# A change to a kernel

A Trainium2 kernel in raw Bass. Each change is traced through the code before it is run; then its result is given, and at the end why.

## The inputs

From the reference program:

~~~python
kernel_name = 'mk_flamingo_gated_d1_seqx_r2_8a8de3'
~~~

The reference program's inputs, by name, type and shape:

~~~text
x: float32 [8, 224, 2048]
ctx_1024: float32 [8, 750, 512]
mask_SxS2_ff0: float32 [224, 750]
g_xattn: float32 [1]
g_ffn: float32 [1]
L0_ffn_Wq: float32 [64, 2048]
L0_ffn_Wr: float32 [48, 64]
L0_ffn_aux_keys: float32 [512, 64]
L0_ffn_aux_values: float32 [512, 2048]
L0_ffn_Wvd: float32 [128, 2048]
L0_ffn_Wvu: float32 [2048, 128]
L0_ffn_Wu1: float32 [512, 2048]
L0_ffn_bu1: float32 [512]
L0_ffn_Wu2: float32 [1, 512]
L0_ffn_bu2: float32 [1]
L0_ffn_gate_w1: float32 []
L0_ffn_gate_bias: float32 []
L0_ffn_log_rel: float32 [512]
~~~

## The kernel

This version passes the check below. Parts that the changes do not touch are left out, as marked.

~~~python
from contextlib import ExitStack
import concourse.bass as bass
from concourse import mybir
ALU = mybir.AluOpType
ACT = mybir.ActivationFunctionType
AX = mybir.AxisListType
F32 = mybir.dt.float32
BF16 = mybir.dt.bfloat16
BATCH, SEQ, HID = 8, 224, 2048
CTX, CDIM = 750, 512
HEADS, KV = 32, 8
REP = HEADS // KV
D = HID // HEADS
GW = REP * D
TOP = 128
REST = SEQ - TOP
QUAD = TOP // REP
NB = REST // QUAD
NCH = 6
CW = 768
LAST = CTX - 5 * 128
MAIN = 512
MID = CTX - MAIN
GROUPS = BATCH * KV
PAIRS = GROUPS // 2
UNITS = REP + NB
NU = GROUPS * UNITS
EPS = 1e-5
BOT, RDIM, NSLOT, TOPK, VB, F1 = 64, 48, 512, 8, 128, HID // 4
KC = HID // 128
ROWS = BATCH * SEQ
TILES = ROWS // 128
B_TILES = TILES - BATCH
TAU_LOW, TAU_HIGH, EARLY_EXIT = 0.5, 2.0, 0.05
STAGE_SLOTS = 3
STATS_AT = {3: (0, 1), 4: (1, 1), 5: (1, 3), 6: (2, 1), 7: (2, 3), 8: (3, 1), 9: (3, 2), 10: (3, 3), 11: (4, 1), 12: (4, 2), 13: (4, 3)}
EARLY = 3
EARLY_AT = GROUPS - 1 - 4 * EARLY
LOG_STEP = 5
FINISH = {7: (0, 1), 8: (2, 3), 9: (4, 5), 10: (6, 7), 11: (8, 9), 12: (10,), 13: (11,), 14: (12, 13)}
GATES = (range(0, 6), range(6, 8), range(8, 10), range(10, 11), range(11, 12), range(12, 13))
ONE_EXP_CAP = 80.0
EULER = 2.718281828459045
RING = 3
def high(ap):
    return ap.bitcast(BF16)[..., 1::2]
def chunk_rows(c):
    return LAST if c == NCH - 1 else 128
def evac_on_dve(n):
    return n % UNITS in (1, 5)
def evacs_before(n, on_dve):
    whole, part = divmod(n, UNITS)
    return sum(whole + (1 if m < part else 0) for m in range(UNITS) if evac_on_dve(m) == on_dve)
def flamingo_block(nc, x_top, x_rest, k_t, v_rows, mask, g_x, av_t, wvd_t, w1_t, wq_t, wr, wr_rows_in, keys_t, log_rel, rel, b1, w2, wvu_t,
                   scalars, spill, out):
    with ExitStack() as ctx:
        def sb(name, shape, dt=F32):
            return ctx.enter_context(nc.sbuf_tensor(name, shape, dt))
        def pb(name, shape):
            return ctx.enter_context(nc.psum_tensor(name, shape, F32))
        def sem(name):
            return ctx.enter_context(nc.semaphore(name))
        ident = sb("ident", [128, 128])
        ones = sb("ones", [128, 128])
        tanh_gx = sb("tanh_gx", [128, 1])
        stats_top = sb("stats_top", [128, 4, 6])
        stats_rest = sb("stats_rest", [128, NB, 6])
        gathered = sb("gathered", [QUAD, NB, REP, 6])
        mv_rest = sb("mv_rest", [QUAD, NB, 2])
        quad = sb("quad", [128, 128])
        own_mv = sb("own_mv", [128, NB, 2])
        own_dev = sb("own_dev", [128, NB])
        own_sq = sb("own_sq", [128, NB])
        own_sum = sb("own_sum", [128, NB])
        ln_mv = sb("ln_mv", [128, 1 + NB, 2])
        ln_ve = sb("ln_ve", [128, 1 + NB])
        ln_half = sb("ln_half", [128, 1 + NB])
        ln_minus = sb("ln_minus", [128, 1 + NB])
        ln_neg = sb("ln_neg", [128, 1 + NB])
        ln_scale = sb("ln_scale", [128, 1 + NB])
        ln_bias = sb("ln_bias", [128, 1 + NB])
        neg_max = sb("neg_max", [128, 4, 1])
        r_den = sb("r_den", [128, UNITS])
        wr_t = sb("wr_t", [BOT, RDIM])
        wr_rows = sb("wr_rows", [RDIM, BOT])
        scal = sb("scal", [128, 4])
        tanh_gf = sb("tanh_gf", [128, 1])
        bn2 = sb("bn2", [128, 4, 6])
        mv_all = sb("mv_all", [128, TILES, 2])
        rstd_all = sb("rstd_all", [128, TILES])
        eps_col = sb("eps_col", [128, TILES])
        half_col = sb("half_col", [128, TILES])
        minus_one = sb("minus_one", [128, TILES])
        euler = sb("euler", [128, TILES])
        top8 = sb("top8", [128, 8])
        last_col = sb("last_col", [128, 8])
        neg_top = sb("neg_top", [128, 1])
        wsum_all = sb("wsum_all", [128, TILES])
        learned = sb("learned", [128, TILES])
        log_var = sb("log_var", [128, TILES])
        log_sum = sb("log_sum", [128, 1])
        log_mean = sb("log_mean", [128, 1])
        log_inv = sb("log_inv", [128, 1])
        norm_var = sb("norm_var", [128, TILES])
        base_scale = sb("base_scale", [128, TILES])
        base_bias = sb("base_bias", [128, TILES])
        aux_scale = sb("aux_scale", [128, TILES])
        scal_neg = sb("scal_neg", [128, 4])
        ga = sb("ga", [128, TILES])
        gb = sb("gb", [128, TILES])
        KEEP = BATCH * HID + KC * F1 + KC * F1 // 2 + 2 * KC * BOT + 2 * NSLOT
        SHARED = 23368
        arena = sb("arena", [128, KEEP + SHARED])
        used = {"keep": 0, "attention": KEEP, "ffn": KEEP}
        def carve(phase, shape, dt=F32):
            words = 1
            for n in shape[1:]:
                words *= n
            words = words * (2 if dt == BF16 else 4) // 4
            at = used[phase]
            used[phase] = at + words
            assert used[phase] <= (KEEP if phase == "keep" else KEEP + SHARED), (phase, used[phase])
            ap = arena[0:shape[0], at:at + words]
            ap = ap.bitcast(BF16) if dt == BF16 else ap
            if len(shape) == 3:
                ap = ap.rearrange("p (a b) -> p a b", a=shape[1])
            elif len(shape) == 4:
                ap = ap.rearrange("p (a b c) -> p a b c", a=shape[1], b=shape[2])
            elif len(shape) == 5:
                ap = ap.rearrange("p (a b c d) -> p a b c d", a=shape[1], b=shape[2], c=shape[3])
            return ap
        xa = carve("keep", [128, BATCH, HID])
        w1_raw = carve("keep", [128, KC, F1])
        w1_lo = carve("keep", [128, KC, F1], BF16)
        wq_cat = carve("keep", [128, KC, 2 * BOT], BF16)
        keys_raw = carve("keep", [128, NSLOT])
        rk_aug = carve("keep", [128, NSLOT])
        wq_at = used["keep"]
        wq_raw = carve("keep", [128, KC, BOT])
        keys_hi = sb("keys_hi", [128, NSLOT], BF16)
        keys_lo = sb("keys_lo", [128, NSLOT], BF16)
        wvu_lo = arena[:, wq_at:wq_at + HID // 2].bitcast(BF16)
        mask_sb = carve("attention", [128, 1 + NB, CTX])
        s_sb = carve("attention", [128, RING, CW])
        p_sb = carve("attention", [128, RING, CW])
        p_lo = carve("attention", [128, RING, CW], BF16)
        xn_top = carve("attention", [128, 2, 2 * GW])
        xn_rest = carve("attention", [128, NB, KV * D])
        k_raw = carve("attention", [128, 2, CTX])
        k_lo = carve("attention", [128, 2, CTX], BF16)
        v_raw = carve("attention", [128, 2, NCH, D])
        v_hi = carve("attention", [128, 2, NCH, D + 1], BF16)
        v_lo = carve("attention", [128, 2, NCH, D], BF16)
        q_t = carve("attention", [128, 2, 2, UNITS, 128], BF16)
        xb = carve("attention", [128, 3, NB, KV * D])
        h_rows = carve("ffn", [128, 2, 512])
        h_hi = carve("ffn", [128, 4, 4, 128], BF16)
        h_lo = carve("ffn", [128, 4, 4, 128], BF16)
        stage_at = used["ffn"] + 3 * HID
        x2b = carve("ffn", [128, B_TILES, HID])
        slots = arena[:, stage_at:stage_at + STAGE_SLOTS * (2 * NSLOT + 2 * VB)].rearrange("p (s n) -> p s n", s=STAGE_SLOTS)
        av_stage = slots[:, :, 0:2 * NSLOT].rearrange("p s (k n) -> p s k n", k=2)
        wvd_stage = slots[:, :, 2 * NSLOT:2 * NSLOT + 2 * VB].rearrange("p s (k n) -> p s k n", k=2)
        v2 = carve("ffn", [128, 4, VB])
        b1_rows = carve("ffn", [128, F1])
        w2_rows = carve("ffn", [128, F1])
        w_rows = carve("ffn", [128, NSLOT])
        w_t = carve("ffn", [128, 4, 128])
        z_cat = carve("ffn", [128, TILES, 2, 128], BF16)
        carve("ffn", [128, 264])
        q_aug = carve("ffn", [128, 128])
        q_cat = carve("ffn", [128, 128], BF16)
        rel_rows = carve("ffn", [128, NSLOT])
        q_tmp = carve("ffn", [64, 128])
        g_rows = carve("ffn", [128, F1])
        wvu = carve("ffn", [128, HID])
        psum = pb("psum", [128, 8, 512])
        flat_ps = psum[:, :, :].rearrange("p b n -> p (b n)")
        mix_ps = psum[:, 6:8, :]
        def score_at(n):
            return 0 if n % 2 == 0 else 2 * 512 - MID
        def score_cols(n, main):
            if n % 2 == 0:
                return slice(0, MAIN) if main else slice(MAIN, CTX)
            return slice(MID, CTX) if main else slice(0, MID)
        def turned_at(n):
            return 3 * 512 + n % 2 * CW
        def main_chunks(n):
            return range(0, 4) if n % 2 == 0 else range(2, NCH)
        def mid_chunks(n):
            return range(4, NCH) if n % 2 == 0 else range(0, 2)
        consts_set = sem("consts_set")
        ident_ready = sem("ident_ready")
        pads_zero = sem("pads_zero")
        v_ones_set = sem("v_ones_set")
        gx_loaded = sem("gx_loaded")
        gx_tanh = sem("gx_tanh")
        mask_loaded = sem("mask_loaded")
        mask_rest_loaded = sem("mask_rest_loaded")
        quad_set = sem("quad_set")
        own_merged = sem("own_merged")
        own_averaged = sem("own_averaged")
        own_step = sem("own_step")
        own_spread = sem("own_spread")
        rest_joined = sem("rest_joined")
        rest_widened = sem("rest_widened")
        top_loaded = [sem(f"top_loaded{b}") for b in range(BATCH)]
        rest_loaded = [sem(f"rest_loaded{i}") for i in range(3)]
        top_summed = sem("top_summed")
        rest_summed = sem("rest_summed")
        rest_gathered = sem("rest_gathered")
        rest_merged = sem("rest_merged")
        rest_spread = sem("rest_spread")
        top_merged = sem("top_merged")
        ln_ve_done = sem("ln_ve_done")
        ln_scale_done = sem("ln_scale_done")
        ln_done = sem("ln_done")
        top_normed = sem("top_normed")
        rest_normed = sem("rest_normed")
        spilled = [sem(f"spilled{i}") for i in range(3)]
        k_loaded = [sem("k_loaded0"), sem("k_loaded1")]
        v_loaded = [sem("v_loaded0"), sem("v_loaded1")]
        k_split = sem("k_split")
        v_hi_done = sem("v_hi_done")
        v_split = sem("v_split")
        q_turned = sem("q_turned")
        q_hi_done = sem("q_hi_done")
        q_split = sem("q_split")
        scored = sem("scored")
        maxed = sem("maxed")
        exped = sem("exped")
        turned = sem("turned")
        evac_a = sem("evac_a")
        evac_v = sem("evac_v")
        p_split = sem("p_split")
        valued = sem("valued")
# ... lines 237 to 248 left out
        small_loaded = sem("small_loaded")
        x2_loaded = [sem(f"x2_loaded{i}") for i in range(B_TILES)]
        v2_loaded = [sem(f"v2_loaded{i}") for i in range(STAGE_SLOTS)]
        v2_ready = sem("v2_ready")
# ... lines 253 to 261 left out
        bn2_done = sem("bn2_done")
        mv2_done = sem("mv2_done")
        rstd2_done = sem("rstd2_done")
        h_staged = sem("h_staged")
# ... lines 266 to 305 left out
        def place(k):
            window, m = divmod(k, UNITS)
            return window, m
        def turned_slot(n):
            u, m = n // UNITS % 2, n % UNITS
            if m < REP:
                return m % 2, (0 if u == 0 else 5) + m // 2
            return u, 2 + (m - REP)
        def turn_range(window):
            return range(0, 4) if window % 2 == 0 else range(4, 7)
        FIRST_TURNS = (range(0, 2), range(2, 5), range(5, 7))
        FIRST_BANK = (1, 0, 1)
        def queries_before(pair):
            return 4 * pair + 2 if pair else 0
        def evac_wait(eng, n):
            if evac_on_dve(n):
                eng.wait_ge(evac_v, evacs_before(n + 1, True))
            else:
                eng.wait_ge(evac_a, evacs_before(n + 1, False))
        def rows_of(t):
            return xa[:, t, :] if t < BATCH else x2b[:, t - BATCH, :]
        def finish_part(t, i):
            tiles = FINISH.get(t, ())
            if len(tiles) == 1:
                return (tiles[0], i // 2) if i % 2 == 0 else None
            return (tiles[i // 4], i % 4) if tiles else None
        ORDER = [u for t in sorted(FINISH) for u in FINISH[t]]
        def parts_before(u, n):
            return 4 * ORDER.index(u) + n
        TAIL_BANKS = {(TILES - 2, 0): 7, (TILES - 2, 1): 0, (TILES - 2, 2): 1, (TILES - 2, 3): 3,
                      (TILES - 1, 0): 4, (TILES - 1, 1): 5, (TILES - 1, 2): 2, (TILES - 1, 3): 7}
        def aux_ps(u, n):
            return psum[:, TAIL_BANKS.get((u, n), 7), :]
        FIRST = -2 * UNITS
        TO_CLOSE = 2
        @block.sync
        def _(sp):
            def load_rest(b):
                sp.dma_start(xb[:, b % 3], x_rest[b]).then_inc(rest_loaded[b % 3], 16)
            def load_top(b):
                sp.dma_start(xa[:, b, :], x_top[b]).then_inc(top_loaded[b], 16)
            def load_k(g):
                for part in range(2):
                    sp.dma_start(k_raw[D * part:D * part + D, g % 2, :], k_t[g]).then_inc(k_loaded[g % 2], 16)
            def load_v(g):
                sp.dma_start(v_raw[:, g % 2], v_rows[g].rearrange("p (c d) -> p c d", c=NCH)).then_inc(v_loaded[g % 2], 16)
            def gather_rest(b):
                sp.wait_ge(rest_summed, b + 1)
                for r in range(REP):
                    sp.dma_start(gathered[:, :, r, :], stats_rest[QUAD * r:QUAD * r + QUAD]).then_inc(rest_gathered, 16)
            def spread_rest(b):
                sp.wait_ge(rest_merged, b)
                for r in range(REP):
                    sp.dma_start(ln_mv[QUAD * r:QUAD * r + QUAD, 1:1 + NB, :], mv_rest[:]).then_inc(rest_spread, 16)
            def spill_rest(b):
                sp.wait_ge(x_added, KV * (b + 1))
                for r in range(REP):
                    for j in range(NB):
                        at = b * REST + j * QUAD
                        sp.dma_start(spill[at:at + QUAD].rearrange("i (g r d) -> i g r d", g=KV, r=REP)[:, :, r, :],
                                     xb[QUAD * r:QUAD * r + QUAD, b % 3, j].rearrange("i (g d) -> i g d", g=KV)).then_inc(spilled[b % 3], 16)
            load_top(0)
# ... lines 368 to 402 left out
            def load_piece(i):
                slot = i % STAGE_SLOTS
                sp.dma_start(av_stage[:, slot], av_t[i]).then_inc(v2_loaded[slot], 16)
                sp.dma_start(wvd_stage[:, slot], wvd_t[i]).then_inc(v2_loaded[slot], 16)
# ... lines 407 to 417 left out
            for i in range(STAGE_SLOTS, KC // 2):
                sp.wait_ge(v2_piece, i - STAGE_SLOTS + 1)
                load_piece(i)
                if i - STAGE_SLOTS in (0, 2, 4):
                    u = (i - STAGE_SLOTS) // 2
                    sp.dma_start(x2b[:, u, :], spill[128 * u:128 * u + 128]).then_inc(x2_loaded[u], 16)
            sp.wait_ge(v2_piece, KC // 2)
            for i in range(3, B_TILES):
                sp.dma_start(x2b[:, i, :], spill[128 * i:128 * i + 128]).then_inc(x2_loaded[i], 16)
            for u in ORDER[:-2]:
                sp.wait_ge(y_added, parts_before(u, 4))
# ... lines 429 to 435 left out
        def _(pool):
# ... lines 437 to 454 left out
            def root(i, cols):
                if i == 0:
                    pool.wait_ge(top_merged, 1)
                elif i == 1:
                    pool.wait_ge(rest_joined, 1)
                else:
                    pool.wait_ge(rest_spread, 16 * REP * (i - 1))
                    pool.wait_ge(top_merged, i)
                pool.tensor_scalar(ln_ve[:, cols], ln_mv[:, cols, 1], EPS, float(D), ALU.add, ALU.mult).then_inc(ln_ve_done, 1)
            def factors(i, cols):
                pool.wait_ge(ln_ve_done, i + 1)
                if i >= 2:
                    pool.wait_ge(top_normed, 4 * (i - 1))
                    pool.wait_ge(rest_normed, NB * (i - 1))
                pool.tensor_tensor(ln_scale[:, cols], ln_ve[:, cols], ln_half[:, cols], ALU.pow).then_inc(ln_scale_done, 1)
                pool.wait_ge(ln_scale_done, 2 * i + 1)
                pool.tensor_tensor(ln_neg[:, cols], ln_mv[:, cols, 0], ln_scale[:, cols], ALU.mult).then_inc(ln_scale_done, 1)
                pool.wait_ge(ln_scale_done, 2 * i + 2)
                pool.tensor_tensor(ln_bias[:, cols], ln_neg[:, cols], ln_minus[:, cols], ALU.mult).then_inc(ln_done, 1)
            def split_k(g):
                pool.wait_ge(k_loaded[g % 2], 32 * (g // 2 + 1))
                if g >= 2:
                    pool.wait_ge(scored, UNITS * (g - 1))
                pool.tensor_tensor(k_lo[:, g % 2, :], k_raw[:, g % 2, :], high(k_raw[:, g % 2, :]),
                                   ALU.subtract).then_inc(k_split, 1)
            steps = [0]
            def small(ins):
                steps[0] += 1
                ins.then_inc(small_step, 1)
                pool.wait_ge(small_step, steps[0])
            def root2(first, last):
                cols = slice(first, last)
                pool.wait_ge(mv2_done, last)
                small(pool.tensor_tensor(ga[:, cols], mv_all[:, cols, 1], eps_col[:, cols], ALU.add))
                pool.tensor_tensor(rstd_all[:, cols], ga[:, cols], half_col[:, cols], ALU.pow).then_inc(rstd2_done, last - first)
# ... lines 490 to 500 left out
            for k in range(FIRST, NU):
# ... lines 502 to 523 left out
                if window == GROUPS - 2 and m == 4:
                    root2(0, EARLY)
                if m == 0 and 20 <= window < 22:
                    i = window - 20
# ... lines 528 to 534 left out
            pool.tensor_tensor(keys_lo[:, :], keys_raw, keys_hi[:, :], ALU.subtract).then_inc(keys_split, 1)
            for t in range(EARLY, TILES):
                root2(t, t + 1)
            pool.wait_ge(rstd2_done, TILES)
# ... lines 539 to 553 left out
            def sigmoid(cols):
                small(pool.tensor_scalar(gb[:, cols], ga[:, cols], ONE_EXP_CAP, None, ALU.min))
                small(pool.tensor_tensor(ga[:, cols], euler[:, cols], gb[:, cols], ALU.pow))
                small(pool.tensor_scalar(gb[:, cols], ga[:, cols], 1.0, None, ALU.add))
                small(pool.tensor_tensor(ga[:, cols], gb[:, cols], minus_one[:, cols], ALU.pow))
            for tiles in GATES:
                cols = slice(tiles[0], tiles[-1] + 1)
                pool.wait_ge(dotted, tiles[-1] + 1)
# ... lines 562 to 580 left out
        def _(act):
# ... lines 582 to 584 left out
            def norm_top(pair):
                b, at = pair // 4, pair % 4 * 2 * GW
                act.wait_ge(ln_done, b + 2 if b else 1)
                act.activation(xn_top[:, pair % 2, :], xa[:, b, at:at + 2 * GW], ACT.Identity, bias=ln_bias[:, 0:1],
                               scale=ln_scale[:, 0:1]).then_inc(top_normed, 1)
            def norm_rest(b, j):
                act.wait_ge(ln_done, b + 2)
                cols = slice(0, KV * D if b else 2 * D)
                act.activation(xn_rest[:, j, cols], xb[:, b % 3, j, cols], ACT.Identity, bias=ln_bias[:, 1 + j:2 + j],
                               scale=ln_scale[:, 1 + j:2 + j]).then_inc(rest_normed, 1)
            def round_h(t, j):
                act.wait_ge(h_turned, 4 * t + j + 1)
                if t >= 1:
                    act.wait_ge(w1_quarter, 4 * (t - 1) + j + 1)
                act.activation(h_hi[:, j], psum[:, j % 2, :].rearrange("p (k n) -> p k n", k=4), ACT.Copy).then_inc(h_hi_done, 1)
            def round_q(bank, pair, half, turns, count):
                act.wait_ge(q_turned, count)
                act.activation(q_t[D * half:D * half + D, pair % 2, half, turns[0]:turns[-1] + 1, :],
                               mix_ps[D * half:D * half + D, bank, 0:128 * len(turns)].rearrange("p (t n) -> p t n", n=128),
                               ACT.Copy).then_inc(q_hi_done, 1)
            def round_first(i):
                for half in range(2):
                    round_q(FIRST_BANK[i], 0, half, FIRST_TURNS[i], i + 1)
            norm_top(0)
            round_first(0)
            for k in range(FIRST, NU):
                window, m = place(k)
                n = k + 2
                if 0 <= n < NU and not evac_on_dve(n):
                    act.wait_ge(turned, n + 1)
                    act.activation(p_sb[:, n % RING, :], flat_ps[:, turned_at(n):turned_at(n) + CW], ACT.Copy).then_inc(evac_a, 1)
# ... lines 616 to 657 left out
            def base(u):
                act.wait_ge(base_ready, 1)
                act.activation(rows_of(u), rows_of(u), ACT.Identity, bias=base_bias[:, u:u + 1],
                               scale=base_scale[:, u:u + 1]).then_inc(base_done, 1)
            def query_lo(t):
                act.wait_ge(query_quarter, 4 * t + 4)
                if t >= 1:
                    act.wait_ge(q_ready, t)
                act.activation(q_tmp, psum[BOT:2 * BOT, 3, 0:128], ACT.Copy).then_inc(q_half, 1)
            def store_quarter(u, n):
                act.wait_ge(y_added, parts_before(u, n + 1))
                act.dma_start(out[u, :, 512 * n:512 * n + 512], rows_of(u)[:, 512 * n:512 * n + 512]).then_inc(out_stored, 16)
            def query_hi(t):
                act.wait_ge(q_ready, t + 1)
                if t >= 1:
                    act.wait_ge(routed, t)
                act.activation(q_cat[0:BOT, :], q_aug[0:BOT, :], ACT.Copy).then_inc(q_cat_hi, 1)
            def gelu(t):
                act.wait_ge(preact_done, t + 1)
                act.activation(g_rows, g_rows, ACT.Gelu_apprx_tanh).then_inc(gelu_done, 1)
            def weigh(t):
                act.wait_ge(selected, t + 1)
                act.activation(w_rows, w_rows, ACT.Exp, bias=neg_top[:, :], scale=-1.0, accum_out=wsum_all[:, t:t + 1]).then_inc(weighed, 1)
            def copy_w(t):
                act.wait_ge(w_turned, t + 1)
                act.activation(w_t, psum[:, 6, :].rearrange("p (m n) -> p m n", m=4), ACT.Copy).then_inc(w_t_ready, 1)
            def round_z(t):
                act.wait_ge(z_summed, t + 1)
                act.activation(z_cat[:, t, 0, :], psum[:, 6, 0:128], ACT.Copy).then_inc(z_ready, 1)
# ... lines 687 to 698 left out
            for t in range(1, TILES):
# ... lines 700 to 707 left out
                if t + 1 < TILES:
                    round_h(t + 1, 0)
                if t == LOG_STEP:
                    act.wait_ge(log_in_done, 1)
                    act.activation(log_var[:, :], log_var[:, :], ACT.Ln, bias=1.0).then_inc(log_var_done, 1)
                copy_w(t - 1)
                query_lo(t)
                query_hi(t)
                bases = FINISH.get(t + 1, ())
                if bases:
                    base(bases[0])
# ... lines 719 to 740 left out
        def _(pe):
            pe.wait_ge(ident_ready, 1)
            def turn_first(i):
                pe.wait_ge(top_normed, 1)
                if i == 1:
                    pe.wait_ge(rest_normed, NB)
                if i == 2:
                    pe.wait_ge(q_split, 2)
                turn_rows(0, FIRST_TURNS[i], FIRST_BANK[i])
            def turn_q(window):
                pair = window // 2 + 1
                pe.wait_ge(top_normed, pair + 1)
                pe.wait_ge(rest_normed, NB * (pair // 4) + (2 if pair % 4 == 0 and window % 2 == 0 else NB))
                if window == 0:
                    pe.wait_ge(rest_widened, NB)
                    pe.wait_ge(q_split, 6)
                if window >= 1:
                    pe.wait_ge(x_added, window)
                turn_rows(pair, turn_range(window), (window + 1) % 2)
            def turn_rows(pair, turns, bank):
                at = pair % 4 * 2 * D
                for i, turn in enumerate(turns):
                    if turn < 2:
                        src = xn_top[:, pair % 2, turn * 128:turn * 128 + 128]
                    elif turn < 2 + NB:
                        src = xn_rest[:, turn - 2, at:at + 2 * D]
                    else:
                        src = xn_top[:, pair % 2, GW + (turn - 5) * 128:GW + (turn - 5) * 128 + 128]
                    mm = pe.transpose(mix_ps[:, bank, i * 128:(i + 1) * 128], src, ident[:, :])
                mm.then_inc(q_turned, 1)
# ... lines 771 to 791 left out
            def score_mid(n):
                g = n // UNITS
                half, turn = turned_slot(n)
                if n >= 1:
                    pe.wait_ge(maxed, n)
                for i in range(2):
                    cols = score_cols(n, False)
                    kk = high(k_raw[:, g % 2, cols]) if i == 0 else k_lo[:, g % 2, cols]
                    mm = pe.matmul(flat_ps[:, score_at(n) + cols.start:score_at(n) + cols.stop], q_t[:, g // 2 % 2, half, turn, :], kk,
                                   start=(i == 0), stop=(i == 1))
                mm.then_inc(scored, 1)
            def turn_main(n):
                pe.wait_ge(exped, n + 1)
                if n == 0:
                    pe.wait_ge(pads_zero, 1)
                if n >= 2:
                    evac_wait(pe, n - 2)
                for c in main_chunks(n):
                    at = turned_at(n) + c * 128
                    pe.transpose(flat_ps[:, at:at + 128], s_sb[:, n % RING, c * 128:(c + 1) * 128], ident[:, :])
            def turn_mid(n):
                if n >= 1:
                    evac_wait(pe, n - 1)
                for c in mid_chunks(n):
                    at = turned_at(n) + c * 128
                    mm = pe.transpose(flat_ps[:, at:at + 128], s_sb[:, n % RING, c * 128:(c + 1) * 128], ident[:, :])
                mm.then_inc(turned, 1)
            def value(n):
# ... lines 820 to 826 left out
                evac_wait(pe, n)
                at = m * (D + 1)
                o = mix_ps[:, g % 2, at:at + D + 1]
                for c in range(NCH):
                    rows = chunk_rows(c)
# ... lines 832 to 840 left out
            def turn_h(t, j):
                pe.wait_ge(h_staged, 4 * t + j + 1)
                if t == 0 and j == 0:
                    pe.wait_ge(maxed, NU)
                if t >= 1 or j >= 2:
                    pe.wait_ge(h_split, 4 * t + j - 1)
                for k in range(4):
                    mm = pe.transpose(psum[:, j % 2, k * 128:(k + 1) * 128], h_rows[:, j % 2, k * 128:(k + 1) * 128], ident[:, :])
                mm.then_inc(h_turned, 1)
# ... lines 850 to 901 left out
            def sum_v2(pieces):
                for i in pieces:
                    pe.wait_ge(v2_loaded[i % STAGE_SLOTS], 32 * (1 + i // STAGE_SLOTS))
                    for kk in range(2):
                        for m in range(4):
                            mm = pe.matmul(psum[:, 6, m * 128:(m + 1) * 128], av_stage[:, i % STAGE_SLOTS, kk, m * 128:(m + 1) * 128],
                                           wvd_stage[:, i % STAGE_SLOTS, kk, :], start=(i == 0 and kk == 0 and m == 0),
                                           stop=(i == KC // 2 - 1 and kk == 1), skip_group_check=True)
                    mm.then_inc(v2_piece, 1)
            def aux_part(t, i):
                part = finish_part(t, i)
                if part is None:
                    return
                u, n = part
                if ORDER.index(u) == 0 and n == 0:
# ... lines 917 to 936 left out
            def turn_w(t):
                pe.wait_ge(weighed, t + 1)
                if t == 0:
                    pe.wait_ge(v2_ready, 1)
                if t >= 1:
                    pe.wait_ge(z_split, t)
                for m in range(4):
                    mm = pe.transpose(psum[:, 6, m * 128:(m + 1) * 128], w_rows[:, m * 128:(m + 1) * 128], ident[:, :])
                mm.then_inc(w_turned, 1)
            def sum_z(t):
                pe.wait_ge(w_t_ready, t + 1)
                for m in range(4):
                    mm = pe.matmul(psum[:, 6, 0:128], v2[:, m, :], w_t[:, m, :], start=(m == 0), stop=(m == 3))
                mm.then_inc(z_summed, 1)
# ... lines 951 to 986 left out
            for t in range(1, TILES):
# ... lines 988 to 992 left out
                sum_wide(t, 0)
                if not last:
                    turn_h(t + 1, 0)
                aux_part(t, 1)
# ... lines 997 to 1000 left out
                sum_wide(t, 1, range(1, 2))
                if not last:
                    turn_h(t + 1, 1)
                aux_part(t, 3)
# ... lines 1005 to 1008 left out
                sum_wide(t, 2, range(1, 2))
                if not last:
                    turn_h(t + 1, 2)
                aux_part(t, 5)
                if t == LOG_STEP:
                    pe.wait_ge(log_summed, 1)
                    pe.matmul(psum[:, 7, 0:1], ones[:, :], log_sum[:, 0:1], start=True, stop=True).then_inc(mean_summed, 1)
                sum_wide(t, 3, range(0, 1))
                aux_part(t, 6)
                sum_wide(t, 3, range(1, 2))
                if not last:
                    turn_h(t + 1, 3)
                aux_part(t, 7)
# ... lines 1022 to 1030 left out
        def _(dve):
# ... lines 1032 to 1034 left out
            def top_stats(b, c):
                if c == 0:
                    dve.wait_ge(top_loaded[b], 16)
                ins = dve.bn_stats(stats_top[:, c, :], xa[:, b, 512 * c:512 * c + 512])
                if c == 3:
                    ins.then_inc(top_summed, 1)
            def rest_stats(b, j):
                if j == 0:
                    dve.wait_ge(rest_loaded[b % 3], 16 * (b // 3 + 1))
                ins = dve.bn_stats(stats_rest[:, j, :], xb[:, b % 3, j, :])
                if j == NB - 1:
                    ins.then_inc(rest_summed, 1)
            def merge_top(b):
                dve.wait_ge(top_summed, b + 1)
                dve.bn_aggr(ln_mv[:, 0, :], stats_top[:, :, :]).then_inc(top_merged, 1)
            def merge_rest(b):
                dve.wait_ge(rest_gathered, 16 * REP * b)
                for j in range(NB):
                    ins = dve.bn_aggr(mv_rest[:, j, :], gathered[:, j, :, :])
                ins.then_inc(rest_merged, 1)
            def split_q(bank, pair, half, turns, count):
                dve.wait_ge(q_hi_done, count)
                dve.tensor_tensor(q_t[D - D * half:2 * D - D * half, pair % 2, half, turns[0]:turns[-1] + 1, :],
                                  mix_ps[D * half:D * half + D, bank, 0:128 * len(turns)].rearrange("p (t n) -> p t n", n=128),
                                  q_t[D * half:D * half + D, pair % 2, half, turns[0]:turns[-1] + 1, :],
                                  ALU.subtract).then_inc(q_split, 1)
            def split_first(i):
                for half in range(2):
                    split_q(FIRST_BANK[i], 0, half, FIRST_TURNS[i], 2 * i + half + 1)
            for c in range(4):
                top_stats(0, c)
            merge_top(0)
            for j in range(NB):
                rest_stats(0, j)
            dve.wait_ge(rest_summed, 1)
            for j in range(NB):
                ins = dve.bn_aggr(own_mv[:, j, :], stats_rest[:, j, :])
            ins.then_inc(own_merged, 1)
            split_first(0)
            dve.wait_ge(own_averaged, 1)
            dve.tensor_tensor(own_dev[:, :], own_mv[:, :, 0], psum[:, 5, 0:NB], ALU.subtract).then_inc(own_step, 1)
            dve.wait_ge(own_step, 1)
            dve.tensor_tensor(own_sq[:, :], own_dev[:, :], own_dev[:, :], ALU.mult).then_inc(own_step, 1)
            dve.wait_ge(own_step, 2)
            dve.tensor_tensor(own_sum[:, :], own_sq[:, :], own_mv[:, :, 1], ALU.add).then_inc(own_step, 1)
            dve.tensor_copy(ln_mv[:, 1:1 + NB, 0], psum[:, 5, 0:NB])
            dve.wait_ge(own_spread, 1)
            dve.tensor_copy(ln_mv[:, 1:1 + NB, 1], psum[:, 3, 0:NB]).then_inc(rest_joined, 1)
            dve.wait_ge(mask_loaded, 16)
            dve.wait_ge(gx_tanh, 1)
            def add_part(g, units):
                b, slot = g // KV, g % KV
                o = mix_ps[:, g % 2, 0:UNITS * (D + 1)].rearrange("p (m e) -> p m e", m=UNITS)
                if units[0] == 0:
                    dve.wait_ge(valued, UNITS * (g + 1))
                    inverse = mix_ps[:, g % 2, 512 - UNITS:512]
                    dve.reciprocal(inverse, o[:, :, D]).then_inc(den_done, 1)
                    dve.wait_ge(den_done, 2 * g + 1)
                    dve.tensor_scalar(r_den[:, :], inverse, tanh_gx[:, 0:1], None, ALU.mult).then_inc(den_done, 1)
                    dve.wait_ge(den_done, 2 * g + 2)
                for m in units:
                    if m < REP:
                        xs = xa[:, b, slot * GW + m * D:slot * GW + m * D + D]
                    else:
                        xs = xb[:, b % 3, m - REP, slot * D:slot * D + D]
                    ins = dve.scalar_tensor_tensor(xs, o[:, m, 0:D], r_den[:, m:m + 1], xs, ALU.mult, ALU.add)
                if units[-1] == UNITS - 1:
                    ins.then_inc(x_added, 1)
            def stats_of(t):
                if t >= BATCH:
                    dve.wait_ge(x2_loaded[t - BATCH], 16)
                if t >= 1:
                    dve.wait_ge(mv2_done, t)
                for c in range(4):
                    bank_stats(t, c)
                merge2(t)
            def bank_stats(t, c):
                ins = dve.bn_stats(bn2[:, c, :], rows_of(t)[:, 512 * c:512 * c + 512])
                if c == 3:
                    ins.then_inc(bn2_done, 1)
            def merge2(t):
                dve.wait_ge(bn2_done, t + 1)
                dve.bn_aggr(mv_all[:, t, :], bn2[:, :, :]).then_inc(mv2_done, 1)
            def stage_h(t, j):
                rows = rows_of(t)
                if j == 0:
                    dve.wait_ge(rstd2_done, t + 1)
                if t >= 1 or j >= 2:
                    dve.wait_ge(h_turned, 4 * t + j - 1)
                dve.tensor_scalar(h_rows[:, j % 2, :], rows[:, 512 * j:512 * j + 512], mv_all[:, t, 0:1], rstd_all[:, t:t + 1],
                                  ALU.subtract, ALU.mult).then_inc(h_staged, 1)
            def next_stats(window, m):
                if (window, m) in ((0, 2), (0, 5), (1, 2), (1, 5)):
                    for j in {(0, 2): (0, 1), (0, 5): (2,)}.get((window, m), ()):
                        rest_stats(1, j)
                    for c in {(1, 2): (0, 1), (1, 5): (2, 3)}.get((window, m), ()):
                        top_stats(1, c)
                b, at = divmod(window + 5, KV)
                b += 1
                if m == 2 and window >= 3 and b < BATCH and at < NB:
                    rest_stats(b, at)
                elif m == 2 and window >= 3 and b < BATCH and at < NB + 4:
                    top_stats(b, at - NB)
            def split_h(t, j):
                dve.wait_ge(h_hi_done, 4 * t + j + 1)
                dve.tensor_tensor(h_lo[:, j], psum[:, j % 2, :].rearrange("p (k n) -> p k n", k=4), h_hi[:, j],
                                  ALU.subtract).then_inc(h_split, 1)
            for k in range(FIRST, NU + TO_CLOSE):
                window, m = place(k)
                n = k + 4
                if n == REP:
                    dve.wait_ge(mask_rest_loaded, 16)
                if 0 <= n < NU:
                    dve.wait_ge(scored, n + 1)
                    dve.tensor_tensor_reduce(s_sb[:, n % RING, 0:CTX], flat_ps[:, score_at(n):score_at(n) + CTX],
                                             mask_sb[:, max(n % UNITS - REP + 1, 0), :],
                                             -1.0, 3.4e38, ALU.add, ALU.min, neg_max[:, n % 4, :]).then_inc(maxed, 1)
                n = k + 2
                if 0 <= n < NU and evac_on_dve(n):
                    dve.wait_ge(turned, n + 1)
                    dve.tensor_copy(p_sb[:, n % RING, :], flat_ps[:, turned_at(n):turned_at(n) + CW]).then_inc(evac_v, 1)
                if m == 0 and window >= 1:
                    add_part(window - 1, range(0, 3))
                if m == 1 and window >= 1:
                    add_part(window - 1, range(3, UNITS))
                pair = window // 2 + 1
                if m in (4, 5) and 1 <= pair < PAIRS:
                    split_q((window + 1) % 2, pair, m - 4, turn_range(window), 2 * (window + 3) + m - 4 + 1)
                if k in (-2, -1):
                    split_first(k + 3)
                next_stats(window, m)
                b = window // KV + 1
                if 0 <= window < GROUPS and b < BATCH:
                    if window % KV == 2 and m == 2:
                        merge_top(b)
                        merge_rest(b)
                if m == 2 and EARLY_AT <= window < EARLY_AT + 4 * EARLY:
                    u, c = divmod(window - EARLY_AT, 4)
                    if c == 0:
                        dve.wait_ge(x_added, KV * (u + 1))
                        if u >= 1:
                            dve.wait_ge(mv2_done, u)
                    bank_stats(u, c)
                    if c == 3:
                        merge2(u)
                if k == NU - 5:
                    stage_h(0, 0)
                    stage_h(0, 1)
                if k in (NU - 3, NU - 2):
                    split_h(0, k - (NU - 3))
                    stage_h(0, k - (NU - 3) + 2)
            dve.wait_ge(x_added, GROUPS)
            for b in range(BATCH - 3, BATCH - 1):
                dve.wait_ge(spilled[b % 3], 16 * REP * NB * (b // 3 + 1))
            dve.memset(q_aug[BOT:128, :], 0.0).then_inc(pads_set, 1)
            dve.wait_ge(pads_set, 2)
            dve.memset(q_aug[BOT:BOT + 1, :], 1.0)
            def dot(t):
                dve.wait_ge(gelu_done, t + 1)
                dve.tensor_tensor_reduce(g_rows, g_rows, w2_rows, 1.0, 0.0, ALU.mult, ALU.add, learned[:, t:t + 1]).then_inc(dotted, 1)
            def select(t):
                router = psum[:, 4, :]
                dve.wait_ge(routed, t + 1)
                dve.max(top8[:, :], router).then_inc(topped, 1)
                dve.wait_ge(topped, 3 * t + 1)
                if t >= 1:
                    dve.wait_ge(w_turned, t)
                dve.match_replace(w_rows, top8[:, :], router, -3.0e38).then_inc(topped, 1)
                dve.wait_ge(topped, 3 * t + 2)
                dve.tensor_tensor(w_rows, router, w_rows, ALU.is_equal).then_inc(topped, 1)
                dve.wait_ge(topped, 3 * t + 3)
                if t == 0:
                    dve.wait_ge(rel_rows_loaded, 16)
                dve.scalar_tensor_tensor(w_rows, w_rows, -1.0e30, rel_rows, ALU.mult, ALU.add).then_inc(logits_done, 1)
                dve.wait_ge(logits_done, t + 1)
                dve.tensor_tensor_reduce(w_rows, psum[:, 5, :], w_rows, -1.0, 3.4e38, ALU.add, ALU.min, neg_top[:, :]).then_inc(selected, 1)
            def preact(t):
                if t == 0:
                    dve.wait_ge(rows_loaded, 32)
                dve.wait_ge(w1_quarter, 4 * t + 4)
                if t >= 1:
                    dve.wait_ge(dotted, t)
                dve.tensor_tensor(g_rows, psum[:, 2, :], b1_rows, ALU.add).then_inc(preact_done, 1)
            def join_query(t):
                dve.wait_ge(q_half, t + 1)
                dve.tensor_tensor(q_aug[0:BOT, :], psum[0:BOT, 3, 0:128], q_tmp, ALU.add).then_inc(q_ready, 1)
            def split_query(t):
                dve.wait_ge(q_cat_hi, t + 1)
                dve.tensor_tensor(q_cat[BOT:128, :], q_aug[0:BOT, :], q_cat[0:BOT, :], ALU.subtract).then_inc(q_cat_done, 1)
            def finish(t, i):
                part = finish_part(t, i)
                if part is None:
                    return
                u, n = part
                if n == 0:
                    dve.wait_ge(base_done, ORDER.index(u) + 1)
                    if u < TILES - 1:
                        dve.wait_ge(gate_ready, u + 1)
                dve.wait_ge(aux_summed, parts_before(u, n) + 1)
                rows = rows_of(u)[:, 512 * n:512 * n + 512]
                dve.scalar_tensor_tensor(rows, aux_ps(u, n), aux_scale[:, u:u + 1], rows, ALU.mult, ALU.add).then_inc(y_added, 1)
            def split_z(t):
                dve.wait_ge(z_ready, t + 1)
                dve.tensor_tensor(z_cat[:, t, 1, :], psum[:, 6, 0:128], z_cat[:, t, 0, :], ALU.subtract).then_inc(z_split, 1)
            def late_stats(t, at):
                for u, place_of in STATS_AT.items():
                    if place_of == (t, at):
                        stats_of(u)
            split_h(0, 2)
            stage_h(1, 0)
            split_h(0, 3)
            stage_h(1, 1)
            split_h(1, 0)
            stage_h(1, 2)
            late_stats(0, 1)
            split_h(1, 1)
            stage_h(1, 3)
            split_h(1, 2)
            stage_h(2, 0)
            join_query(0)
            split_query(0)
            for t in range(1, TILES):
                preact(t - 1)
                finish(t - 1, 7)
                split_h(t, 3)
                if t + 1 < TILES:
                    stage_h(t + 1, 1)
                finish(t, 0)
                if t == 1:
                    select(0)
                dot(t - 1)
                if t + 1 < TILES:
                    split_h(t + 1, 0)
                    stage_h(t + 1, 2)
                finish(t, 1)
                join_query(t)
                split_query(t)
                late_stats(t, 1)
                finish(t, 2)
                if t == LOG_STEP:
                    dve.wait_ge(log_var_done, 1)
                    dve.tensor_reduce(log_sum[:, :], log_var[:, :], AX.X, ALU.add).then_inc(log_summed, 1)
                if t + 1 < TILES:
                    split_h(t + 1, 1)
                    stage_h(t + 1, 3)
                finish(t, 3)
                select(t)
                split_z(t - 1)
                late_stats(t, 2)
                finish(t, 4)
                if t + 1 < TILES:
                    split_h(t + 1, 2)
                if t + 2 < TILES:
                    stage_h(t + 2, 0)
                finish(t, 5)
                late_stats(t, 3)
                if t == LOG_STEP:
                    dve.wait_ge(mean_summed, 1)
                    dve.tensor_scalar(log_mean[:, :], psum[:, 7, 0:1], 1.0 / ROWS, 1e-6, ALU.mult, ALU.add).then_inc(mean_scaled, 1)
                    dve.wait_ge(mean_scaled, 1)
                    dve.reciprocal(log_inv[:, :], log_mean[:, :]).then_inc(mean_inverted, 1)
                finish(t, 6)
            done = [0]
            def last(ins):
                done[0] += 1
                ins.then_inc(last_step, 1)
                dve.wait_ge(last_step, done[0])
            def column(i):
                return last_col[:, i:i + 1]
            preact(TILES - 1)
            finish(TILES, 0)
            dot(TILES - 1)
            finish(TILES, 1)
            split_z(TILES - 1)
            dve.wait_ge(last_exped, 1)
            last(dve.tensor_scalar(column(1), column(0), 3.0e38, 1.0, ALU.min, ALU.add))
            last(dve.reciprocal(column(2), column(1)))
            last(dve.tensor_scalar(column(1), column(2), 2.5 / (TAU_HIGH - TAU_LOW), norm_var[:, TILES - 1:TILES], ALU.mult, ALU.add))
            dve.tensor_scalar(column(3), column(1), 0.0, 1.0, ALU.max, ALU.min).then_inc(last_clipped, 1)
            finish(TILES, 2)
            dve.wait_ge(last_exped, 2)
            last(dve.tensor_scalar(column(5), column(4), 3.0e38, 1.0, ALU.min, ALU.add))
            last(dve.reciprocal(column(6), column(5)))
            last(dve.scalar_tensor_tensor(column(5), column(6), EARLY_EXIT, column(6), ALU.is_ge, ALU.mult))
            dve.wait_ge(factor_ready, 1)
            last(dve.tensor_tensor(aux_scale[:, TILES - 1:TILES], column(5), column(7), ALU.mult))
            for i in range(3, 8):
                finish(TILES, i)
_OUT = (BATCH, SEQ, HID)
def kernel(**inputs):
    import numpy as _np
    import concourse.bacc as _bacc
    from concourse import mybir as _mybir
    from concourse.bass_utils import run_bass_kernel_spmd as _run
    nc = _bacc.Bacc("TRN2", target_bir_lowering=False, num_devices=1, dynamic_dma_scratch_size=1024)
    a = {k: _np.asarray(v) for k, v in inputs.items()}
    c, xs, mk = a["ctx_1024"], a["x"], a["mask_SxS2_ff0"]
    v = _np.zeros((BATCH, NCH * 128, KV, D), _np.float32)
    v[:, 0:CTX] = c.reshape(BATCH, CTX, KV, D)
    mask = _np.concatenate([mk[0:TOP].reshape(1, TOP, CTX),
                            _np.broadcast_to(mk[TOP:].reshape(NB, 1, QUAD, CTX), (NB, REP, QUAD, CTX)).reshape(NB, TOP, CTX)])
    laid = {
        "x_top": xs[:, 0:TOP],
        "x_rest": xs[:, TOP:].reshape(BATCH, NB, QUAD, KV, REP, D).transpose(0, 4, 2, 1, 3, 5).reshape(BATCH, TOP, NB, KV * D),
        "k_t": c.transpose(0, 2, 1).reshape(GROUPS, D, CTX),
        "v_rows": v.reshape(BATCH, NCH, 128, KV, D).transpose(0, 3, 2, 1, 4).reshape(GROUPS, 128, NCH * D),
        "mask": mask.transpose(1, 0, 2),
        "g_x": _np.broadcast_to(a["g_xattn"].reshape(1, 1), (128, 1)),
        "av_t": a["L0_ffn_aux_values"].T.reshape(KC // 2, 2, 128, NSLOT).transpose(0, 2, 1, 3),
        "wvd_t": a["L0_ffn_Wvd"].T.reshape(KC // 2, 2, 128, VB).transpose(0, 2, 1, 3),
        "w1_t": a["L0_ffn_Wu1"].T.reshape(4, 4, 128, F1).transpose(0, 2, 1, 3),
        "wq_t": a["L0_ffn_Wq"].T.reshape(KC, 128, BOT).transpose(1, 0, 2),
        "wr": a["L0_ffn_Wr"].T,
        "wr_rows": a["L0_ffn_Wr"],
        "keys_t": a["L0_ffn_aux_keys"].T,
        "log_rel": a["L0_ffn_log_rel"].reshape(1, NSLOT),
        "rel": _np.broadcast_to(a["L0_ffn_log_rel"].reshape(1, NSLOT), (128, NSLOT)),
        "b1": _np.broadcast_to(a["L0_ffn_bu1"].reshape(1, F1), (128, F1)),
        "w2": _np.broadcast_to(a["L0_ffn_Wu2"].reshape(1, F1), (128, F1)),
        "wvu_t": a["L0_ffn_Wvu"].T,
        "scalars": _np.broadcast_to(_np.concatenate([a[n].reshape(1) for n in (
            "g_ffn", "L0_ffn_gate_w1", "L0_ffn_gate_bias", "L0_ffn_bu2")]).reshape(1, 4), (128, 4)),
    }
    arrays, args = {}, []
    for name, v in laid.items():
        v = _np.ascontiguousarray(v)
        arrays[f"in_{name}"] = v
        args.append(nc.dram_tensor(f"in_{name}", v.shape, _mybir.dt.from_np(v.dtype), kind="ExternalInput").ap())
    spill = nc.dram_tensor("spill", (BATCH * REST, HID), F32, kind="Internal").ap()
    o = nc.dram_tensor("out_0", (TILES, 128, HID), F32, kind="ExternalOutput").ap()
    flamingo_block(nc, *args, spill, o)
    r = _run(nc, [arrays], core_ids=[0])
    got = r.results[0]["out_0"].reshape(ROWS, HID)
    top = got[0:BATCH * TOP].reshape(BATCH, TOP, HID)
    rest = got[BATCH * TOP:].reshape(BATCH, REST, HID)
    return _np.ascontiguousarray(_np.concatenate([top, rest], axis=1))
~~~

## The check

Each version is built for the chip and then run in the instruction-level simulator with its race detector on. The run must end, and the outputs must be finite and agree with the reference within bounds. A version can fail by a data race, a semaphore race, a deadlock, NaN or inf, wrong values, a read of memory that it has not written, or a refusal by the build. The simulator fills memory that was never written with NaN and refuses most reads of bytes that still belong to an earlier tile.

## Change 1, to the kernel above

~~~diff
--- before.py
+++ after.py
@@ -33,12 +33,12 @@
 B_TILES = TILES - BATCH
 TAU_LOW, TAU_HIGH, EARLY_EXIT = 0.5, 2.0, 0.05
 STAGE_SLOTS = 3
-STATS_AT = {3: (0, 1), 4: (1, 1), 5: (1, 3), 6: (2, 1), 7: (2, 3), 8: (3, 1), 9: (3, 2), 10: (3, 3), 11: (4, 1), 12: (4, 2), 13: (4, 3)}
+LATE_STATS = {1: (4, 5), 2: (6, 7), 3: (8, 9), 4: (10, 11), 5: (12, 13)}
 EARLY = 3
 EARLY_AT = GROUPS - 1 - 4 * EARLY
-LOG_STEP = 5
-FINISH = {7: (0, 1), 8: (2, 3), 9: (4, 5), 10: (6, 7), 11: (8, 9), 12: (10,), 13: (11,), 14: (12, 13)}
-GATES = (range(0, 6), range(6, 8), range(8, 10), range(10, 11), range(11, 12), range(12, 13))
+LOG_STEP = 6
+FINISH = {8: (0, 1), 9: (2, 3), 10: (4, 5), 11: (6, 7), 12: (8, 9), 13: (10, 11), 14: (12, 13)}
+GATES = (range(0, 7), range(7, 9), range(9, 10), range(10, 11), range(11, 12), range(12, 13))
 ONE_EXP_CAP = 80.0
 EULER = 2.718281828459045
 RING = 3
@@ -1236,17 +1236,24 @@
             def split_z(t):
                 dve.wait_ge(z_ready, t + 1)
                 dve.tensor_tensor(z_cat[:, t, 1, :], psum[:, 6, 0:128], z_cat[:, t, 0, :], ALU.subtract).then_inc(z_split, 1)
-            def late_stats(t, at):
-                for u, place_of in STATS_AT.items():
-                    if place_of == (t, at):
-                        stats_of(u)
+            def late_stats(t, i):
+                if t not in LATE_STATS:
+                    return
+                u, c = LATE_STATS[t][i // 4], i % 4
+                if c == 0:
+                    if u >= BATCH:
+                        dve.wait_ge(x2_loaded[u - BATCH], 16)
+                    dve.wait_ge(mv2_done, u)
+                bank_stats(u, c)
+                if c == 3:
+                    merge2(u)
             split_h(0, 2)
             stage_h(1, 0)
             split_h(0, 3)
             stage_h(1, 1)
             split_h(1, 0)
             stage_h(1, 2)
-            late_stats(0, 1)
+            stats_of(EARLY)
             split_h(1, 1)
             stage_h(1, 3)
             split_h(1, 2)
@@ -1256,10 +1263,12 @@
             for t in range(1, TILES):
                 preact(t - 1)
                 finish(t - 1, 7)
+                late_stats(t - 1, 7)
                 split_h(t, 3)
                 if t + 1 < TILES:
                     stage_h(t + 1, 1)
                 finish(t, 0)
+                late_stats(t, 0)
                 if t == 1:
                     select(0)
                 dot(t - 1)
@@ -1267,10 +1276,11 @@
                     split_h(t + 1, 0)
                     stage_h(t + 1, 2)
                 finish(t, 1)
+                late_stats(t, 1)
                 join_query(t)
                 split_query(t)
-                late_stats(t, 1)
                 finish(t, 2)
+                late_stats(t, 2)
                 if t == LOG_STEP:
                     dve.wait_ge(log_var_done, 1)
                     dve.tensor_reduce(log_sum[:, :], log_var[:, :], AX.X, ALU.add).then_inc(log_summed, 1)
@@ -1278,22 +1288,24 @@
                     split_h(t + 1, 1)
                     stage_h(t + 1, 3)
                 finish(t, 3)
+                late_stats(t, 3)
                 select(t)
                 split_z(t - 1)
-                late_stats(t, 2)
                 finish(t, 4)
+                late_stats(t, 4)
                 if t + 1 < TILES:
                     split_h(t + 1, 2)
                 if t + 2 < TILES:
                     stage_h(t + 2, 0)
                 finish(t, 5)
-                late_stats(t, 3)
+                late_stats(t, 5)
                 if t == LOG_STEP:
                     dve.wait_ge(mean_summed, 1)
                     dve.tensor_scalar(log_mean[:, :], psum[:, 7, 0:1], 1.0 / ROWS, 1e-6, ALU.mult, ALU.add).then_inc(mean_scaled, 1)
                     dve.wait_ge(mean_scaled, 1)
                     dve.reciprocal(log_inv[:, :], log_mean[:, :]).then_inc(mean_inverted, 1)
                 finish(t, 6)
+                late_stats(t, 6)
             done = [0]
             def last(ins):
                 done[0] += 1
~~~

### Trace

1. The diff, hunk by hunk.
- Constants: `STATS_AT` becomes `LATE_STATS` (tiles 4 to 13 over t = 1 to 5). `LOG_STEP` goes 5 to 6. `FINISH` now starts at 8 and ends `12: (8, 9), 13: (10, 11), 14: (12, 13)`. `GATES` starts with `range(0, 7)`.
- `late_stats(t, i)`: one `bank_stats` per place; it touches `bn2`, `mv_all`, `x2_loaded`, `bn2_done`, `mv2_done`.
- DVE prologue: `stats_of(EARLY)` replaces `late_stats(0, 1)`.
- DVE loop: `late_stats(t - 1, 7)` at the top, then `late_stats(t, 0)` to `late_stats(t, 6)` after the matching `finish` calls; the calls at the old places go.

2. Do the statistics still cover each tile once and in order? TILES = 1792/128 = 14. Tiles 0 to 2 come from the EARLY block and 3 from `stats_of(3)`, which waits `mv2_done` 3. At t=1 places 0 to 3 do tile 4, and places 4 to 7 do tile 5, with place 7 run at the top of t=2. At t=3 they do 8 and 9; at t=5, 12 and 13, with `bank_stats(13, 3)` and `merge2(13)` at the top of t=6. Increments of `bn2_done` and `mv2_done` reach 14. Before rewriting `bn2`, `dve.wait_ge(mv2_done, u)` holds quarter 0 until the previous aggregation has finished, and `merge2` waits `bn2_done` u+1. Quarters 1 to 3 write other slices. The coverage is sound.

3. Are means and rstd ready for `stage_h`? `stage_h(t + 2, 0)` at t=2 waits `rstd2_done` 5; tile 4 was merged at place (1, 3). At t=3 it stages tile 5, merged at the top of t=2. At t=11 it stages 13, merged at t=6. No wait precedes its own producer on DVE.

4. Do the x2 loads arrive? Tile 8 is now read from place (3, 0) and waits `x2_loaded[0]`, whose load the SP issues after `v2_piece` 1. Tile 9 starts at (3, 4), tile 10 at (4, 0), tile 11 at (4, 4), tiles 12 and 13 at (5, 0) and (5, 4). Apart from tile 8, slightly earlier by one place, these are later than the old places. The calls to `sum_v2` are left out, so the exact piece timing for tile 8 cannot be formed; the wait on `x2_loaded` at least orders the read after the landed data.

5. Does the moved log step close on itself? ACT at t=6 waits `log_in_done` after `round_h(7, 0)`. The pool needs all 14 roots, so `mv2_done` 14, issued at the top of DVE's t=6 before any wait on `log_var_done`. DVE then reduces into `log_sum`, PE waits `log_summed` before the matmul into bank 7 column 0, and DVE reads it behind `mean_summed`. `finish_part(6, i)` is None, as is t=7, so no aux part shares bank 7 at that time. `base(0)` at ACT's t=7 waits `base_ready`, one step after `log_inv`, the same distance as between old steps 5 and 6. No cycle shows.

6. Gates: `range(0, 7)` needs `dotted` 7, from `dot(6)` at t=7; it is first used by `finish(8, 0)`. `range(7, 9)` needs `dotted` 9, from t=9, and tile 7 finishes at t=11. Tile 9 needs `dotted` 10 (t=10), used at t=12. Tiles 10 and 11 need `dotted` 11 and 12, at t=11 and 12, used at t=13. Tile 12 needs `dotted` 13, from `dot(12)` in t=13, used by `finish(14, 0)`. The groups cover 0 to 12 once each. These close.

7. Is every part of the new FINISH table executed by DVE? `finish_part` with two tiles gives `(tiles[i // 4], i % 4)`, so t=13 has i=0..3 for tile 10 and i=4..7 for tile 11. In the old table `13: (11,)` made odd i return None, so places 0, 2, 4, 6 were enough.
The loop `for t in range(1, TILES)` ends at t=13. Its body issues `finish(t - 1, 7)` at the top, then `finish(t, 0)` through `finish(t, 6)`. Place 7 of t=13 would be issued at the top of t=14, which does not exist. After the loop the calls are `preact(TILES - 1)`, `finish(TILES, 0)`, `dot(TILES - 1)`, `finish(TILES, 1)`, `split_z(TILES - 1)`, `finish(TILES, 2)` and `for i in range(3, 8): finish(TILES, i)`. None is `finish(13, 7)`. Part (11, 3) is never added.
For t=8 to 12 the part at place 7 is issued at the top of the next trip, t=9 to 13, so only t=13 loses one.

8. Counts. ORDER is 0 to 13, so `parts_before(11, 3)` = 47 and `parts_before(12, 0)` = 48. Up to `finish(13, 6)`, which is (11, 2), `y_added` is 47. The final trip on PE prints `aux_part(t, 7)` without a last-trip condition, so PE does produce part (11, 3) in bank 7, being outside `TAIL_BANKS`. DVE goes on to `finish(14, 0)`, part (12, 0), which waits `aux_summed` 49. That part also uses bank 7. The body of `aux_part` is left out, so the exact wait before reusing bank 7 is unseen; a wait for the previous reader would want `y_added` 48 and stop there, as only 47 exist. Then PE waits for DVE and DVE for PE.

9. If PE did not stop there, does the run end anyway? DVE adds 8 more parts, making 47 + 8 = 55. `store_quarter(13, 3)` would wait `parts_before(13, 4)` = 56, which no instruction can reach. The calls are left out, yet a stored last quarter needs that wait. On SP, `ORDER[:-2]` ends with u=11 and waits for 48, which a count of 47 cannot meet while DVE is held at (12, 0). Both paths end in a hang.

10. Could another failure come first? If bank 7 were reused with no wait for part (11, 3), nothing reads the old contents, so the missing read itself creates no race there. A store of tile 11 released by a later part's increment would hold wrong values, but the run must still finish, and the 56th increment is absent. The other places of the diff close in steps 2 to 6.

11. Weighing: the lost `finish(13, 7)` is certain on every schedule, since it is a call missing from the program. It leaves `y_added` one short of the 48 needed at the tail hand-over and of the 56 needed for the last store. The forecast is a deadlock near the end, with PE, DVE and the storing queues waiting on one another.

Verdict before the run: it deadlocks (chance of passing: 3 in 100).

### Result

The version deadlocked.

~~~text
DeadlockException: Deadlock detected!
simulate(): machine quiescent with 54 timeline(s) still parked — deadlock:
  core 0 I-23454: parked on SemWait { wait: SyncWait { sync_type: semaphore, id: 235, ant_name: Some("y_added"), wait_mode: sem_ge_imm, wait_value: Some(48), wait_reg: None }, receive_overhead_ns: 29 }
  core 0 I-26587: parked on SemWait { wait: SyncWait { sync_type: semaphore, id: 233, ant_name: Some("aux_summed"), wait_mode: sem_ge_imm, wait_value: Some(49), wait_reg: None }, receive_overhead_ns: 7 }
~~~

## Trying a fix

Step 7 found this: `finish(13, 7)` is never issued. Hence `y_added` stops at 47 below the parked wait for 48, while `finish(TILES, 0)` is parked on `aux_summed` 49. The repair must add part (11, 3) after `preact(TILES - 1)`, matching the loop's order and keeping the new `FINISH`.

~~~diff
--- before.py
+++ after.py
@@ -1315,4 +1315,5 @@
                 return last_col[:, i:i + 1]
             preact(TILES - 1)
+            finish(TILES - 1, 7)
             finish(TILES, 0)
             dot(TILES - 1)
~~~

The added call waits for `aux_summed` 48, reads bank 7 and brings `y_added` to 48 before `finish(TILES, 0)`; the eight tail parts then reach 56. The failing run already passed `preact(TILES - 1)`, so the place adds no wait in front of it. The statistics place 7 is already covered at t = 6. The risk lies in left-out tail waits and bank reuse that the deadlock hid, but those counts follow an unchanged `ORDER`. Chance of passing: 88 in 100.

The patched version passed the check.

The run confirms the count: with `finish(TILES - 1, 7)` added, the check passes; the patched version was not run on a chip. The patch cures the fault, since the missing quarter is now added to the output and its increment exists. It gives up no part of the change: the new `FINISH`, `GATES` and `LATE_STATS` stay. The forecast's doubt about left-out tail waits did not come true in this run.

## Why change 1 failed

The rule comes from the code's counts: a wait never passes when the increments that it still lacks are never issued, or come only after waits that depend on it. With `finish(13, 7)` missing, the 48th increment of `y_added` could come only from `finish(TILES, 0)`, which was parked on `aux_summed` 49. That PE held part (12, 0) back for `y_added` 48 is inferred, since the body of `aux_part` is left out. The old table kept clear of this because odd places of the last trip carried no part, so the loop needed no call after its end. A chip would hang too (not run): the Trainium skill on debugging hangs lists unsatisfiable semaphore waits among the usual causes.

The trace in hindsight. The forecast of a deadlock was right. Step 7 decided it, by listing the `finish` calls after the loop, and step 8 gave both thresholds before the run. Steps 8 and 9 rested partly on left-out lines, the wait in `aux_part` and the calls of `store_quarter`. The parked `aux_summed` wait settles that part (12, 0) was not produced; the parked `y_added` wait fits the one supposed on PE, but SP prints the same threshold for tile 11 and the message names no engine. The tile 8 load, left open in step 4, did not stop the patched version, which passed with that code unchanged.

To carry over. When a schedule table is refilled so that a formerly empty last place now carries work, check that a software-pipelined loop which issues that place in the next trip has a matching call after its final trip, and compare the total increments with the last wait.
